# A change to a kernel

A Trainium2 kernel in Tile. Each change is traced through the code before it is run; then its result is given, and at the end why.

## The inputs

From the reference program:

~~~python
kernel_name = 'mk_prb_d1_jaxref_r4_f2f730'
~~~

The reference program's inputs, by name, type and shape:

~~~text
L0_attn_x: float32 [16, 512, 256]
L0_attn_Wq: float32 [256, 256]
L0_attn_Wk: float32 [256, 256]
L0_attn_Wv: float32 [256, 256]
L0_attn_Wo: float32 [256, 256]
L0_ffn_router_w: float32 [32, 256]
L0_ffn_router_bias: float32 [32]
L0_ffn_gate_w: float32 [32, 128, 256]
L0_ffn_up_w: float32 [32, 128, 256]
L0_ffn_down_w: float32 [32, 256, 128]
L0_ffn_sgate_w: float32 [512, 256]
L0_ffn_sup_w: float32 [512, 256]
L0_ffn_sdown_w: float32 [256, 512]
~~~

## The kernel

This version passes the check below.

~~~python
from contextlib import ExitStack
import numpy as np
import concourse.bass as bass
import concourse.tile as tile
from concourse import mybir
from concourse._compat import with_exitstack
from concourse.ap import dram_disjoint_views
from concourse.masks import make_identity
F32 = mybir.dt.float32
BF16 = mybir.dt.bfloat16
I32 = mybir.dt.int32
U32 = mybir.dt.uint32
AF = mybir.ActivationFunctionType
ALU = mybir.AluOpType
AX = mybir.AxisListType
PSUM = bass.MemoryType.PSUM
DRAM = bass.MemoryType.DRAM
P = 128
B, S, D = 16, 512, 256
NT = S // P
T = B * NT
NH, DH, HP = 16, 16, 32
NC = NH * HP // P
E, H, TOPK = 32, 128, 4
HS = H * TOPK
BLK = 256
BC = BLK // P
NBLK = (B * S * TOPK + E * (BLK - 1)) // BLK
KMAX = B * S // BLK
NVIEWS = 8
EPS = 1e-5
MASKED = -1e30
LOWEST = -3e38
ROPE_BASE = 10000.0
LAG = 8
ROUNDS = B * 2 * 10
BLOCKS_Q = [[(0, 3, 0)], [(0, 2, 0), (0, 0, 384)], [(0, 1, 0), (1, 1, 256)], [(1, 3, 0)], [(1, 2, 0), (1, 0, 384)]]
BLOCKS_K = [[(0, 0, 0)], [(0, 1, 0), (0, 3, 384)], [(0, 2, 0), (1, 2, 256)], [(1, 0, 0)], [(1, 1, 0), (1, 3, 384)]]
PLACE_K = {(c, k): (j, col) for j, blocks in enumerate(BLOCKS_K) for c, k, col in blocks}
SCATTER_EVERY = 4
R_MOE = 66
R_LAST = 250
EARLY_SHARED = 26
@with_exitstack
def block_kernel(ctx: ExitStack, tc, x, wqkv, wo, rope, rw, rb, wexp, sg, su, sd, out):
    nc = tc.nc
    ctx.enter_context(tc.manual_schedule(engines={mybir.EngineType.PE}))
    const = ctx.enter_context(tc.tile_pool(name="const", bufs=1))
    dram = ctx.enter_context(tc.tile_pool(name="dram", bufs=1, space=DRAM))
    xs = dram.tile([NBLK * BLK, D], F32, tag="xs", name="xs")
    ys = dram.tile([NBLK * BLK, D], F32, tag="ys", name="ys")
    xn_d = dram.tile([B, P, NT, D], F32, tag="xn_d", name="xn_d")
    xt_d = dram.tile([B, P, 2, S], F32, tag="xt_d", name="xt_d")
    acc_d = dram.tile([B, 2, P, 2, D], F32, tag="acc_d", name="acc_d")
    ps_q = ctx.enter_context(tc.tile_pool(name="ps_q", bufs=1, space=PSUM))
    ps_k = ctx.enter_context(tc.tile_pool(name="ps_k", bufs=1, space=PSUM))
    ps_o = ctx.enter_context(tc.tile_pool(name="ps_o", bufs=1, space=PSUM))
    psum = ctx.enter_context(tc.tile_pool(name="psum", bufs=3, space=PSUM))
    x_v = x.rearrange("b (i p) d -> b p i d", p=P)
    out_v = out.rearrange("b (i p) d -> b p i d", p=P)
    xs_v = xs.rearrange("(n p c) d -> n p c d", p=P, c=BC)
    ys_v = ys.rearrange("(n p c) d -> n p c d", p=P, c=BC)
    ident = const.tile([P, P], F32, tag="ident", name="ident")
    make_identity(nc, ident)
    causal = const.tile([P, S], BF16, tag="causal", name="causal")
    nc.gpsimd.memset(causal, 0.0)
    nc.gpsimd.affine_select(
        out=causal[:, S - P :], in_=causal[:, S - P :], compare_op=ALU.is_ge, fill=MASKED, base=0,
        pattern=[[-1, P]], channel_multiplier=1,
    )
    junk = const.tile([P, S], BF16, tag="junk", name="junk")
    tri = const.tile([P, P], BF16, tag="tri", name="tri")
    ones = const.tile([P, P], BF16, tag="ones", name="ones")
    nc.gpsimd.memset(ones, 1.0)
    nc.gpsimd.affine_select(
        out=tri, in_=ones, compare_op=ALU.is_gt, fill=0.0, base=0,
        pattern=[[1, P]], channel_multiplier=-1,
    )
    rw_sb = const.tile([P, 2, E], F32, tag="rw", name="rw_sb")
    rb_sb = const.tile([P, E], F32, tag="rb", name="rb_sb")
    nc.scalar.dma_start(rw_sb, rw.rearrange("(c p) e -> p c e", p=P))
    nc.scalar.dma_start(rb_sb, rb.partition_broadcast(P))
    sg_sb = const.tile([P, 2, HS], F32, tag="sg", name="sg_sb")
    su_sb = const.tile([P, 2, HS], F32, tag="su", name="su_sb")
    sd_sb = const.tile([P, HS // P, D], F32, tag="sd", name="sd_sb")
    nc.scalar.dma_start(sg_sb, sg.rearrange("(c p) h -> p c h", p=P))
    nc.scalar.dma_start(su_sb, su.rearrange("(c p) h -> p c h", p=P))
    nc.scalar.dma_start(sd_sb, sd.rearrange("(c p) d -> p c d", p=P))
    wqkv_sb = const.tile([P, 2, 3 * D], F32, tag="wqkv", name="wqkv_sb")
    wo_sb = const.tile([P, 2, D], F32, tag="wo", name="wo_sb")
    rope_sb = const.tile([P, NT, 2, DH // 2], F32, tag="rope", name="rope_sb")
    nc.scalar.dma_start(wqkv_sb, wqkv.rearrange("(c p) e -> p c e", p=P))
    nc.scalar.dma_start(wo_sb, wo.rearrange("(c p) e -> p c e", p=P))
    nc.scalar.dma_start(rope_sb, rope.rearrange("(i p) s e -> p i s e", p=P))
    pos = const.tile([P, T, TOPK], I32, tag="pos", name="pos")
    wtop = const.tile([P, T, TOPK], F32, tag="wtop", name="wtop")
    widx = const.tile([P, NBLK], I32, tag="widx", name="widx")
    def bank(shape, name):
        return psum.tile(shape, F32, tag="m", name=name)
    added, open_sums, hooks = {}, set(), {}
    def sum_so_far(b, i2):
        while (b, i2) in open_sums:
            hooks["go_on"]((b, i2))
        open_sums.add((b, i2))
        return acc_d[b, i2] if added.get((b, i2)) else x_v[b][:, 2 * i2 : 2 * i2 + 2, :]
    def sum_to(b, i2):
        open_sums.discard((b, i2))
        n = added[b, i2] = added.get((b, i2), 0) + 1
        return acc_d[b, i2] if n < 3 else out_v[b][:, 2 * i2 : 2 * i2 + 2, :]
    def shared_steps(pool, b, i2, xt=None, xr=None):
        name = f"{b}_{i2}"
        hold = {"xt": xt, "xr": xr}
        def load():
            if hold["xt"] is None:
                hold["xt"] = pool.tile([P, 2, 2 * P], F32, tag="sxt", name=f"sxt_{name}", bufs=3)
                nc.sync.dma_start(hold["xt"], xt_d[b][:, :, 2 * i2 * P : 2 * (i2 + 1) * P])
        def gate_up(m):
            if m == 0:
                hold["h"] = pool.tile([P, HS // P, 2 * P], F32, tag="hs", name=f"hs_{name}", bufs=2)
            ps = bank([P, 2, 2 * P], f"psgu_{name}_{m}")
            for u, w in ((0, sg_sb), (1, su_sb)):
                for c in range(2):
                    nc.tensor.matmul(
                        ps[:, u, :], lhsT=w[:, c, m * P : (m + 1) * P], rhs=hold["xt"][:, c, :],
                        start=(c == 0), stop=(c == 1),
                    )
            glu(pool, hold["h"][:, m, :], ps, f"s{name}_{m}")
        def down():
            if hold["xr"] is None:
                hold["xr"] = pool.tile([P, 2, D], F32, tag="sxr", name=f"sxr_{name}", bufs=3)
                nc.sync.dma_start(hold["xr"], sum_so_far(b, i2))
            ps = hold["py"] = bank([P, 2, D], f"psd_{name}")
            down_half(0)
        def down_half(il):
            for m in range(HS // P):
                nc.tensor.matmul(
                    hold["py"][:, il, :], lhsT=hold["h"][:, m, il * P : (il + 1) * P],
                    rhs=sd_sb[:, m, :], start=(m == 0), stop=(m == HS // P - 1),
                )
            if il == 1:
                nc.vector.tensor_tensor(hold["xr"], hold["xr"], hold["py"], ALU.add)
                nc.sync.dma_start(sum_to(b, i2), hold["xr"])
        return (
            load,
            [lambda m=m: gate_up(m) for m in range(HS // P)],
            [down, lambda: down_half(1)],
        )
    def glu(pool, dst, ps, name):
        th = pool.tile([P, 2 * P], F32, tag="th", name=f"th_{name}", bufs=3)
        nc.scalar.activation(th, ps[:, 0, :], AF.Tanh, scale=0.5)
        gs = pool.tile([P, 2 * P], F32, tag="gs", name=f"gs_{name}", bufs=3)
        nc.vector.scalar_tensor_tensor(gs, th, 1.0, ps[:, 0, :], ALU.add, ALU.mult)
        nc.vector.scalar_tensor_tensor(dst, gs, 0.5, ps[:, 1, :], ALU.mult, ALU.mult)
    early = ctx.enter_context(ExitStack())
    epool = early.enter_context(tc.tile_pool(name="early", bufs=2, side="right"))
    with ExitStack() as phase:
        big = phase.enter_context(tc.tile_pool(name="route", bufs=1))
        work = phase.enter_context(tc.tile_pool(name="lnwork", bufs=3))
        top8 = big.tile([P, T, 8], F32, tag="top8", name="top8")
        hot = big.tile([P, T, TOPK, E], BF16, tag="hot", name="hot")
        posr = big.tile([P, T, TOPK], F32, tag="posr", name="posr")
        cum = [big.tile([P, E], BF16, tag=f"cum{k}", name=f"cum{k}") for k in range(2)]
        nc.gpsimd.memset(cum[0], 0.0)
        power = big.tile([P, NT], F32, tag="power", name="power")
        nc.gpsimd.memset(power, -0.5)
        iota_e = big.tile([P, E], F32, tag="iota_e", name="iota_e")
        nc.gpsimd.iota(
            iota_e, pattern=[[1, E]], base=0, channel_multiplier=0,
            allow_small_or_imprecise_dtypes=True,
        )
        zero = big.tile([P, 8 * D], F32, tag="zero", name="zero")
        nc.vector.memset(zero, 0.0)
        zeros = list(range(0, NBLK, 4))
        xin, xts, chosen, before = {}, {}, {}, {}
        def load(b):
            xin[b] = work.tile([P, NT, D], F32, tag="xin", name=f"xin_{b}", bufs=6)
            nc.sync.dma_start(xin[b], x_v[b])
        def clear(b):
            for n in zeros[b * len(zeros) // B : (b + 1) * len(zeros) // B]:
                m = min(4, NBLK - n)
                nc.sync.dma_start(
                    xs[n * BLK : (n + m) * BLK, :].rearrange("(p r) d -> p (r d)", p=P),
                    zero[:, : m * BC * D],
                )
        def norm(b):
            bn = work.tile([P, NT, 6], F32, tag="bn", name=f"bn_{b}")
            mv = work.tile([P, NT, 2], F32, tag="mv", name=f"mv_{b}")
            for i in range(NT):
                nc.vector.bn_stats(bn[:, i, :], xin[b][:, i, :])
                nc.vector.bn_aggr(mv[:, i, :], bn[:, i, :])
            rs = work.tile([P, NT], F32, tag="rs", name=f"rs_{b}")
            nc.gpsimd.tensor_scalar_add(rs, mv[:, :, 1], EPS)
            nc.gpsimd.tensor_tensor(rs, rs, power, ALU.pow)
            xn = work.tile([P, NT, D], F32, tag="xn", name=f"xn_{b}")
            for i in range(NT):
                nc.gpsimd.tensor_scalar(
                    xn[:, i, :], xin[b][:, i, :], mv[:, i, 0:1], rs[:, i : i + 1],
                    ALU.subtract, ALU.mult,
                )
            nc.sync.dma_start(xn_d[b], xn)
            return xn
        def turn(b, xn):
            pool, tag = ((ps_q, "q"), (ps_k, "k"))[b % 2]
            pt = pool.tile([P, 2, S], F32, tag=tag, name=f"ptx_{b}")
            for c in range(2):
                for i in range(NT):
                    nc.tensor.transpose(
                        pt[:, c, i * P : (i + 1) * P], xn[:, i, c * P : (c + 1) * P], ident
                    )
            xts[b] = work.tile([P, 2, S], F32, tag="xt", name=f"xt_{b}")
            nc.scalar.copy(xts[b], pt)
            nc.sync.dma_start(xt_d[b], xts[b])
        def route(b):
            ts = slice(b * NT, (b + 1) * NT)
            pl = bank([P, NT, E], f"pl_{b}")
            for i in range(NT):
                for c in range(2):
                    nc.tensor.matmul(
                        pl[:, i, :], lhsT=xts[b][:, c, i * P : (i + 1) * P], rhs=rw_sb[:, c, :],
                        start=(c == 0), stop=(c == 1),
                    )
            lg = work.tile([P, NT, E], F32, tag="lg", name=f"lg_{b}")
            nc.vector.tensor_tensor(
                lg, pl, rb_sb.unsqueeze(1).to_broadcast([P, NT, E]), ALU.add
            )
            idx8 = work.tile([P, NT, 8], U32, tag="idx8", name=f"idx8_{b}")
            for i in range(NT):
                nc.vector.max(top8[:, b * NT + i, :], lg[:, i, :])
                nc.vector.max_index(idx8[:, i, :], top8[:, b * NT + i, :], lg[:, i, :])
            idxf = work.tile([P, NT, TOPK], F32, tag="idxf", name=f"idxf_{b}")
            nc.vector.tensor_copy(idxf, idx8[:, :, :TOPK])
            nc.vector.tensor_tensor(
                hot[:, ts, :, :],
                idxf.unsqueeze(3).to_broadcast([P, NT, TOPK, E]),
                iota_e.unsqueeze(1).unsqueeze(1).to_broadcast([P, NT, TOPK, E]),
                ALU.is_equal,
            )
            two = work.tile([P, NT, 2, E], BF16, tag="two", name=f"two_{b}")
            nc.gpsimd.tensor_tensor(two, hot[:, ts, 0:2, :], hot[:, ts, 2:4, :], ALU.add)
            ch = chosen[b] = work.tile([P, NT, E], BF16, tag="chosen", name=f"chosen_{b}")
            nc.gpsimd.tensor_tensor(ch, two[:, :, 0, :], two[:, :, 1, :], ALU.add)
            bf = before[b] = work.tile([P, NT, E], BF16, tag="before", name=f"before_{b}")
            nc.gpsimd.tensor_copy(bf[:, 0, :], cum[b % 2])
            for i in range(NT):
                nc.gpsimd.tensor_tensor(
                    bf[:, i + 1, :] if i + 1 < NT else cum[(b + 1) % 2],
                    bf[:, i, :], ch[:, i, :], ALU.add,
                )
        def rank(b):
            ts = slice(b * NT, (b + 1) * NT)
            pr = bank([P, NT, E], f"pr_{b}")
            nc.tensor.matmul(pr, lhsT=tri, rhs=chosen[b], start=True, stop=False)
            nc.tensor.matmul(pr, lhsT=ones, rhs=before[b], start=False, stop=True)
            picked = work.tile([P, NT, TOPK, E], F32, tag="picked", name=f"picked_{b}", bufs=2)
            nc.vector.tensor_tensor(
                picked, hot[:, ts, :, :], pr.unsqueeze(2).to_broadcast([P, NT, TOPK, E]), ALU.mult
            )
            nc.vector.tensor_reduce(posr[:, ts, :], picked, AX.X, ALU.add)
        xns, steps = {}, {}
        for b in range(3):
            load(b)
        for it in range(B + 3):
            if it + 3 < B:
                load(it + 3)
            if it < B:
                xns[it] = norm(it)
                clear(it)
            gu, dn = [], []
            if 2 <= it < B + 2:
                b = it - 2
                steps[b] = shared_steps(epool, b, 0, xts[b][:, :, : 2 * P], xin[b][:, 0:2, :])
                gu = steps[b][1]
            if it >= 3:
                dn = steps.pop(it - 3)[2]
            if gu:
                gu[0]()
            if 1 <= it < B + 1:
                turn(it - 1, xns.pop(it - 1))
            if dn:
                dn[0]()
            if gu:
                gu[1]()
            if dn:
                dn[1]()
            if gu:
                gu[2]()
            if 1 <= it < B + 1:
                route(it - 1)
            if 2 <= it < B + 2:
                rank(it - 2)
            if gu:
                gu[3]()
        pc = bank([P, E], "pc")
        nc.tensor.matmul(pc, lhsT=ones, rhs=cum[B % 2], start=True, stop=True)
        total = big.tile([P, E], F32, tag="total", name="total")
        nc.vector.tensor_copy(total, pc)
        iota_k = big.tile([P, KMAX], F32, tag="iota_k", name="iota_k")
        nc.gpsimd.iota(
            iota_k, pattern=[[BLK, KMAX]], base=0, channel_multiplier=0,
            allow_small_or_imprecise_dtypes=True,
        )
        over = big.tile([P, E, KMAX], F32, tag="over", name="over")
        nc.vector.tensor_tensor(
            over,
            total.unsqueeze(2).to_broadcast([P, E, KMAX]),
            iota_k.unsqueeze(1).to_broadcast([P, E, KMAX]),
            ALU.is_gt,
        )
        nblk = big.tile([P, E], F32, tag="nblk", name="nblk")
        nc.vector.tensor_reduce(nblk, over, AX.X, ALU.add)
        ends = [big.tile([P, E], F32, tag=f"ends{k}", name=f"ends{k}") for k in range(2)]
        nc.vector.tensor_copy(ends[0], nblk)
        end, nxt = ends
        step = 1
        while step < E:
            nc.vector.tensor_copy(nxt[:, :step], end[:, :step])
            nc.vector.tensor_tensor(nxt[:, step:], end[:, step:], end[:, : E - step], ALU.add)
            end, nxt = nxt, end
            step *= 2
        first = big.tile([P, E], BF16, tag="first", name="first")
        nc.vector.tensor_tensor(first, end, nblk, ALU.subtract)
        q = T // 4
        for k in range(4):
            ts = slice(k * q, (k + 1) * q)
            fp = work.tile([P, q * TOPK, E], BF16, tag="fp", name=f"fp{k}", bufs=2)
            nc.vector.tensor_tensor(
                fp, hot[:, ts, :, :].rearrange("p t j e -> p (t j) e"),
                first.unsqueeze(1).to_broadcast([P, q * TOPK, E]), ALU.mult,
            )
            fb = work.tile([P, q * TOPK], F32, tag="fb", name=f"fb{k}", bufs=2)
            nc.vector.tensor_reduce(fb, fp, AX.X, ALU.add)
            nc.vector.scalar_tensor_tensor(
                fb, fb, float(BLK), posr[:, ts, :].rearrange("p t j -> p (t j)"),
                ALU.mult, ALU.add,
            )
            nc.vector.tensor_copy(pos[:, ts, :].rearrange("p t j -> p (t j)"), fb)
        nc.vector.tensor_tensor(
            wtop, top8[:, :, 0:TOPK], top8[:, :, 0:1].to_broadcast([P, T, TOPK]), ALU.subtract
        )
        nc.scalar.activation(wtop, wtop, AF.Exp)
        ssum = big.tile([P, T], F32, tag="ssum", name="ssum")
        nc.vector.tensor_reduce(ssum, wtop, AX.X, ALU.add)
        nc.vector.tensor_scalar_max(ssum, ssum, 1e-12)
        nc.vector.reciprocal(ssum, ssum)
        nc.vector.tensor_tensor(
            wtop, wtop, ssum.unsqueeze(2).to_broadcast([P, T, TOPK]), ALU.mult
        )
        iota_b = big.tile([P, NBLK], F32, tag="iota_b", name="iota_b")
        nc.gpsimd.iota(
            iota_b, pattern=[[1, NBLK]], base=0, channel_multiplier=0,
            allow_small_or_imprecise_dtypes=True,
        )
        iota_p = big.tile([P, 1], F32, tag="iota_p", name="iota_p")
        nc.gpsimd.iota(
            iota_p, pattern=[[0, 1]], base=0, channel_multiplier=1,
            allow_small_or_imprecise_dtypes=True,
        )
        bexp = big.tile([P, NBLK], F32, tag="bexp", name="bexp")
        third = NBLK // 3
        for k in range(3):
            bs = slice(k * third, (k + 1) * third)
            past = work.tile([P, third, E], F32, tag="past", name=f"past{k}", bufs=1)
            nc.vector.tensor_tensor(
                past,
                end.unsqueeze(1).to_broadcast([P, third, E]),
                iota_b[:, bs].unsqueeze(2).to_broadcast([P, third, E]),
                ALU.is_le,
            )
            nc.vector.tensor_reduce(bexp[:, bs], past, AX.X, ALU.add)
        nc.vector.tensor_scalar(bexp, bexp, float(E - 1), float(P), ALU.min, ALU.mult)
        nc.vector.tensor_scalar_add(bexp, bexp, iota_p)
        nc.vector.tensor_copy(widx, bexp)
    def interleaved_shared(pool, halves):
        made = [shared_steps(pool, *half) for half in halves]
        out = []
        for n in range(len(made) + 1):
            dn = made[n - 1][2] if n else []
            gu = made[n][1] if n < len(made) else []
            if gu:
                def begin(n=n):
                    for m in (0, 1) if n == 0 else (n + 1,):
                        if m < len(made):
                            made[m][0]()
                    made[n][1][0]()
                out.append((1.7, begin))
                out.append((1.7, gu[1]))
            if dn:
                out.append((1.7, dn[0]))
            if gu:
                out.append((1.7, gu[2]))
            if dn:
                out.append((1.7, dn[1]))
            if gu:
                out.append((1.7, gu[3]))
        return out
    def expert_steps(pool):
        w, xb, xt, ht = {}, {}, {}, {}
        def fetch(n):
            w[n] = pool.tile([P, 3 * D], F32, tag="w", name=f"w_{n}", bufs=5)
            nc.gpsimd.indirect_dma_start(
                out=w[n], out_offset=None, in_=wexp,
                in_offset=bass.IndirectOffsetOnAxis(ap=widx[:, n : n + 1], axis=0),
            )
            xb[n] = pool.tile([P, BC, D], F32, tag="xb", name=f"xb_{n}", bufs=5)
            nc.sync.dma_start(xb[n], xs_v[n])
        def turned(n):
            pt = bank([P, 2, BLK], f"pxt_{n}")
            rows = xb.pop(n)
            for c in range(BC):
                for dc in range(2):
                    nc.tensor.transpose(
                        pt[:, dc, c * P : (c + 1) * P], rows[:, c, dc * P : (dc + 1) * P], ident
                    )
            xt[n] = pool.tile([P, 2, BLK], F32, tag="xbt", name=f"xbt_{n}", bufs=3)
            nc.scalar.copy(xt[n], pt)
        def gate_up(n):
            pg = bank([P, 2, BLK], f"pg_{n}")
            rows = xt.pop(n)
            for u in range(2):
                for dc in range(2):
                    at = (2 * u + dc) * H
                    nc.tensor.matmul(
                        pg[:, u, :], lhsT=w[n][:, at : at + H], rhs=rows[:, dc, :],
                        start=(dc == 0), stop=(dc == 1),
                    )
            ht[n] = pool.tile([P, BLK], F32, tag="ht", name=f"ht_{n}", bufs=3)
            glu(pool, ht[n], pg, f"e{n}")
        def down(n):
            py = bank([P, BC, D], f"py_{n}")
            h = ht.pop(n)
            for c in range(BC):
                nc.tensor.matmul(
                    py[:, c, :], lhsT=h[:, c * P : (c + 1) * P], rhs=w[n][:, 2 * D :],
                    start=True, stop=True,
                )
            w.pop(n)
            yb = pool.tile([P, BC, D], F32, tag="yb", name=f"yb_{n}", bufs=3)
            nc.scalar.copy(yb, py)
            nc.sync.dma_start(ys_v[n], yb)
        def step(n):
            if n == -2:
                for k in range(3):
                    fetch(k)
            elif 0 <= n + 3 < NBLK and n >= 0:
                fetch(n + 3)
            if 0 <= n < NBLK:
                gate_up(n)
            if 0 <= n + 2 < NBLK:
                turned(n + 2)
            if 0 <= n - 1 < NBLK:
                down(n - 1)
        return [(3.0, lambda n=n: step(n)) for n in range(-2, NBLK + 1)]
    def combine_steps(pool):
        xr = {}
        def step(b, i):
            t = b * NT + i
            i2, il = divmod(i, 2)
            if il == 0:
                xr[b, i2] = pool.tile([P, 2, D], F32, tag="cxr", name=f"cxr_{b}_{i2}", bufs=3)
                nc.sync.dma_start(xr[b, i2], sum_so_far(b, i2))
            yg = pool.tile([P, TOPK, D], F32, tag="yg", name=f"yg_{t}", bufs=4)
            for j in range(TOPK):
                nc.gpsimd.indirect_dma_start(
                    out=yg[:, j, :], out_offset=None, in_=ys,
                    in_offset=bass.IndirectOffsetOnAxis(ap=pos[:, t, j : j + 1], axis=0),
                )
            for j in range(TOPK):
                nc.vector.scalar_tensor_tensor(
                    xr[b, i2][:, il, :], yg[:, j, :], wtop[:, t, j : j + 1], xr[b, i2][:, il, :],
                    ALU.mult, ALU.add,
                )
            if il == 1:
                nc.sync.dma_start(sum_to(b, i2), xr.pop((b, i2)))
        return [((b, i // 2), lambda b=b, i=i: step(b, i)) for b in range(B) for i in range(NT)]
    with ExitStack() as phase:
        fixed = phase.enter_context(tc.tile_pool(name="afix", bufs=1))
        work = phase.enter_context(tc.tile_pool(name="awork", bufs=2))
        qk = [fixed.tile([P, 2 * NH, HP], F32, tag=f"qk{i}", name=f"qk{i}") for i in range(2)]
        for i in range(2):
            nc.gpsimd.memset(qk[i], 0.0)
            nc.gpsimd.memset(qk[i][:, NH:, DH : DH + 1], -1.0)
        va = [
            [fixed.tile([P, NH, HP], F32, tag=f"va{s}{i}", name=f"va{s}{i}") for i in range(NT)]
            for s in range(2)
        ]
        for s in range(2):
            for i in range(NT):
                nc.gpsimd.memset(va[s][i], 0.0)
                nc.gpsimd.memset(va[s][i][:, :, DH : DH + 1], 1.0)
        top = [
            [fixed.tile([P, P], F32, tag=f"top{c}{i}", name=f"top{c}{i}") for i in range(NT)]
            for c in range(2)
        ]
        for c in range(2):
            for i in range(NT):
                nc.gpsimd.memset(top[c][i], 0.0)
        xts, kts, qts, ots, oTs, pes = {}, {}, {}, {}, {}, {}
        def fetch(b):
            xts[b] = work.tile([P, 2, S], F32, tag="xt", name=f"axt_{b}", bufs=1)
            nc.sync.dma_start(xts[b], xt_d[b])
        def project(b, i):
            if i == 0:
                kts[b] = work.tile([P, NC, S], F32, tag="kt", name=f"kt_{b}")
                qts[b] = work.tile([P, NC, S], F32, tag="qt", name=f"qt_{b}")
            tok = slice(i * P, (i + 1) * P)
            pqk = bank([P, 2 * D], f"pqk_{b}_{i}")
            for c in range(2):
                nc.tensor.matmul(
                    pqk, lhsT=xts[b][:, c, tok], rhs=wqkv_sb[:, c, : 2 * D],
                    start=(c == 0), stop=(c == 1),
                )
            pv = bank([P, D], f"pv_{b}_{i}")
            for c in range(2):
                nc.tensor.matmul(
                    pv, lhsT=xts[b][:, c, tok], rhs=wqkv_sb[:, c, 2 * D :],
                    start=(c == 0), stop=(c == 1),
                )
            nc.scalar.copy(va[b % 2][i][:, :, :DH], pv.rearrange("p (h e) -> p h e", e=DH))
            half = DH // 2
            pq3 = pqk.rearrange("p (a e) -> p a e", e=half)
            tcos = work.tile([P, 4 * NH, half], F32, tag="tcos", name=f"tcos_{b}_{i}", bufs=1)
            tsin = work.tile([P, 4 * NH, half], F32, tag="tsin", name=f"tsin_{b}_{i}", bufs=1)
            for dst, s in ((tcos, 0), (tsin, 1)):
                nc.vector.tensor_tensor(
                    dst, pq3,
                    rope_sb[:, i, s, :].unsqueeze(1).to_broadcast([P, 4 * NH, half]),
                    ALU.mult,
                )
            c4 = tcos.rearrange("p (h s) e -> p h s e", s=2)
            s4 = tsin.rearrange("p (h s) e -> p h s e", s=2)
            nc.vector.tensor_tensor(
                qk[i % 2][:, :, :half], c4[:, :, 0, :], s4[:, :, 1, :], ALU.subtract
            )
            nc.vector.tensor_tensor(
                qk[i % 2][:, :, half:DH], c4[:, :, 1, :], s4[:, :, 0, :], ALU.add
            )
        def turn(b, i):
            tok = slice(i * P, (i + 1) * P)
            for dst, h0 in ((qts[b], 0), (kts[b], NH)):
                pt = bank([P, NC, P], f"pt_{b}_{i}_{h0}")
                for c in range(NC):
                    nc.tensor.transpose(
                        pt[:, c, :],
                        qk[i % 2][:, h0 + 4 * c : h0 + 4 * c + 4, :].rearrange("p h e -> p (h e)"),
                        ident,
                    )
                nc.scalar.copy(dst[:, :, tok], pt)
        def scores(r):
            jobs = []
            if r < ROUNDS:
                b, s = divmod(r, 20)
                p, s = divmod(s, 10)
                g0 = 0 if s % 2 == 0 else 2
                sq = ps_q.tile([P, 2, S], F32, tag="q", name=f"sq_{r}")
                jobs.append([
                    (sq[:, h, col : col + (i + 1) * P],
                     qts[b][(g0 + h) * HP : (g0 + h) * HP + DH, 2 * p + c, i * P : (i + 1) * P],
                     kts[b][(g0 + h) * HP : (g0 + h) * HP + DH, 2 * p + c, : (i + 1) * P])
                    for c, i, col in BLOCKS_Q[s // 2] for h in range(2)
                ])
            if r >= LAG:
                bk, sk = divmod(r - LAG, 20)
                pk, sk = divmod(sk, 10)
                k0 = 2 if sk % 2 == 0 else 0
                st = ps_k.tile([P, 2, S], F32, tag="k", name=f"sk_{r}")
                jobs.append([
                    (st[:, h, col : col + S - k * P],
                     kts[bk][(k0 + h) * HP : (k0 + h) * HP + DH + 1, 2 * pk + c, k * P : (k + 1) * P],
                     qts[bk][(k0 + h) * HP : (k0 + h) * HP + DH + 1, 2 * pk + c, k * P :])
                    for c, k, col in BLOCKS_K[sk // 2] for h in range(2)
                ])
            for n in range(max(len(job) for job in jobs)):
                for job in jobs:
                    if n < len(job):
                        dst, lhsT, rhs = job[n]
                        nc.tensor.matmul(dst, lhsT=lhsT, rhs=rhs, start=True, stop=True)
            if r < ROUNDS:
                for c, i, col in BLOCKS_Q[s // 2]:
                    n = (i + 1) * P
                    for h in range(2):
                        at = (g0 + h) * HP + DH
                        nc.vector.tensor_tensor_reduce(
                            out=junk[:, :n], in0=sq[:, h, col : col + n], in1=causal[:, S - n :],
                            scale=1.0, scalar=LOWEST, op0=ALU.add, op1=ALU.max,
                            accum_out=top[c][i][:, at : at + 1],
                        )
            if r >= LAG:
                j = sk // 2
                pe = work.tile([P, 2, S], F32, tag="pe", name=f"pe_{r}", bufs=8)
                nc.scalar.activation(pe, st, AF.Exp, scale=DH ** -0.5)
                for _, _, col in BLOCKS_K[j]:
                    diag = pe[:, :, col : col + P]
                    nc.gpsimd.affine_select(
                        out=diag, in_=diag, compare_op=ALU.is_ge, fill=0.0, base=0,
                        pattern=[[0, 2], [1, P]], channel_multiplier=-1,
                    )
                pes[bk, pk, j, k0 // 2] = pe
        def maxima(b, p, c):
            pt = bank([P, S], f"pm_{b}_{p}_{c}")
            for i in range(NT):
                nc.tensor.transpose(pt[:, i * P : (i + 1) * P], top[c][i], ident)
            dst = qts[b][:, 2 * p + c, :]
            nc.vector.tensor_tensor(dst, dst, pt, ALU.add)
        pos_o = {}
        def values(b, p, c):
            po = ps_o.tile([P, S], F32, tag="o", name=f"po_{b}_{p}_{c}")
            for k in range(NT):
                j, col = PLACE_K[c, k]
                for g in range(4):
                    nc.tensor.matmul(
                        po[g * HP : (g + 1) * HP, k * P :],
                        lhsT=va[b % 2][k][:, 8 * p + 4 * c + g, :],
                        rhs=pes[b, p, j, g // 2][:, g % 2, col : col + S - k * P],
                        start=(k == 0), stop=(k == NT - 1), skip_group_check=True,
                    )
            oc = work.tile([P, S], F32, tag="oc", name=f"oc_{b}_{p}_{c}")
            nc.scalar.copy(oc, po)
            pos_o[b, p, c] = oc
        def normalized(b, p, c):
            oc = pos_o.pop((b, p, c))
            if c == 0:
                ots[b, p] = work.tile([P, NT, P], F32, tag="ot", name=f"ot_{b}_{p}")
            pt = bank([P, NT, P], f"pot_{b}_{p}_{c}")
            for i in range(NT):
                nc.tensor.transpose(pt[:, i, :], oc[:, i * P : (i + 1) * P], ident)
            p4 = pt.rearrange("p i (g e) -> p i g e", e=HP)
            rs = work.tile([P, NT, 4], F32, tag="rs", name=f"rs_{b}_{p}_{c}")
            nc.vector.reciprocal(rs, p4[:, :, :, DH])
            nc.vector.tensor_tensor(
                ots[b, p][:, :, 4 * c * DH : 4 * (c + 1) * DH].rearrange(
                    "p i (g e) -> p i g e", e=DH
                ),
                p4[:, :, :, :DH],
                rs.unsqueeze(3).to_broadcast([P, NT, 4, DH]),
                ALU.mult,
            )
        def turned(b, p):
            ot = ots.pop((b, p))
            pt = bank([P, S], f"pto_{b}_{p}")
            for i in range(NT):
                nc.tensor.transpose(pt[:, i * P : (i + 1) * P], ot[:, i, :], ident)
            oTs[b, p] = work.tile([P, S], F32, tag="oT", name=f"oT_{b}_{p}", bufs=3)
            nc.scalar.copy(oTs[b, p], pt)
        def finish(b, i2):
            xr = work.tile([P, 2, D], F32, tag="xr", name=f"xr_{b}_{i2}")
            nc.sync.dma_start(xr, sum_so_far(b, i2))
            pa = bank([P, 2, D], f"pa_{b}_{i2}")
            for il in range(2):
                i = 2 * i2 + il
                for c in range(2):
                    nc.tensor.matmul(
                        pa[:, il, :], lhsT=oTs[b, c][:, i * P : (i + 1) * P], rhs=wo_sb[:, c, :],
                        start=(c == 0), stop=(c == 1),
                    )
            nc.vector.tensor_tensor(xr, xr, pa, ALU.add)
            nc.sync.dma_start(sum_to(b, i2), xr)
        events = {}
        def at(r, cost, step):
            events.setdefault(r, []).append((cost, step))
        for b in range(B):
            for p in range(2):
                r = 20 * b + 10 * p
                at(r + 6, 0.43, lambda b=b, p=p: maxima(b, p, 0))
                at(r + 10, 0.43, lambda b=b, p=p: maxima(b, p, 1))
                for c, rv in ((0, r + 14), (1, r + 18)):
                    at(rv, 2.3, lambda b=b, p=p, c=c: values(b, p, c))
                    at(rv + 1, 0.43, lambda b=b, p=p, c=c: normalized(b, p, c))
                at(r + 20, 0.43, lambda b=b, p=p: turned(b, p))
            for i2 in range(2):
                at(20 * b + 31 + i2, 1.7, lambda b=b, i2=i2: finish(b, i2))
            if b + 1 < B:
                at(20 * b + 6, 0.0, lambda b=b: fetch(b + 1))
                for i in range(NT):
                    at(20 * b + 9 + 2 * i, 2.6, lambda b=b, i=i: project(b + 1, i))
                    at(20 * b + 10 + 2 * i, 0.9, lambda b=b, i=i: turn(b + 1, i))
        views = dram_disjoint_views(xs, NVIEWS)
        def scatter(b, part):
            if part == 0:
                rows[b] = epool.tile([P, NT, D], F32, tag="rows", name=f"rows_{b}", bufs=3)
                nc.sync.dma_start(rows[b], xn_d[b])
                return
            i = part - 1
            for j in range(TOPK):
                t = b * NT + i
                nc.gpsimd.indirect_dma_start(
                    out=views[(t * TOPK + j) % NVIEWS],
                    out_offset=bass.IndirectOffsetOnAxis(ap=pos[:, t, j : j + 1], axis=0),
                    in_=rows[b][:, i, :],
                    in_offset=None,
                )
        rows = {}
        for b in range(B):
            at(max(0, SCATTER_EVERY * (b - 1)), 0.0, lambda b=b: scatter(b, 0))
            for i in range(NT):
                at(SCATTER_EVERY * b + i * SCATTER_EVERY // NT, 0.0, lambda b=b, i=i: scatter(b, i + 1))
        halves = [(b, 1) for b in range(B)]
        n1 = EARLY_SHARED - B
        fill = interleaved_shared(epool, halves[:n1])
        fetch(0)
        done = 0
        for i in range(NT):
            project(0, i)
            for cost, step in fill[:2]:
                step()
            del fill[:2]
            turn(0, i)
        state = {"stage": 0, "fill": fill, "owed": 0.0, "pool": None, "combine": [], "half": None}
        def combine():
            if state["combine"]:
                key, step = state["combine"][0]
                if key not in open_sums or state["half"] == key:
                    del state["combine"][0]
                    state["half"] = None if state["half"] else key
                    step()
        def go_on(key):
            if state["half"] == key:
                combine()
            else:
                state["fill"].pop(0)[1]()
        hooks["go_on"] = go_on
        def begin(stage, r):
            for _, step in state["fill"]:
                step()
            (early if stage == 1 else state["pool"]).close()
            state["pool"] = ExitStack()
            pool = state["pool"].enter_context(
                tc.tile_pool(name=f"fill{stage}", bufs=2, side="right")
            )
            if stage == 1:
                state["fill"] = expert_steps(pool)
            else:
                state["fill"] = interleaved_shared(pool, halves[n1:])
                state["combine"] = combine_steps(pool)
            state["stage"] = stage
        last = ROUNDS + LAG + 6
        spent_until = {0: R_MOE, 1: R_LAST, 2: ROUNDS}
        busy = {r: sum(c for c, _ in events.get(r, [])) + 1.25 for r in range(last + 4)}
        for r in range(last + 4):
            if state["stage"] == 0 and r == R_MOE:
                begin(1, r)
            if state["stage"] == 1 and r == R_LAST:
                begin(2, r)
            if r < ROUNDS + LAG:
                scores(r)
            left = sum(c for c, _ in state["fill"])
            until = spent_until[state["stage"]]
            if r < until:
                level = (left + state["owed"] + sum(busy[k] for k in range(r, until))) / (until - r)
                state["owed"] = level - busy[r]
            else:
                state["owed"] = 1e9
            spent = 0.0
            todo = list(events.get(r, []))
            while state["fill"] and spent + state["fill"][0][0] / 2 < state["owed"]:
                cost, step = state["fill"].pop(0)
                step()
                spent += cost
                if todo:
                    todo.pop(0)[1]()
            state["owed"] = 0.0
            for _, step in todo:
                step()
            if state["stage"] == 2:
                for _ in range(2 * T if r >= ROUNDS - 4 else 1):
                    combine()
        state["pool"].close()
def kernel(**inputs):
    import concourse.bacc as bacc
    from concourse.bass_utils import run_bass_kernel_spmd
    given = {k: np.asarray(v) for k, v in inputs.items()}
    def heads_first(name):
        return given[name].transpose(0, 2, 1).reshape(E, 2, P, H).transpose(0, 2, 1, 3).reshape(E, P, D)
    inv = (1.0 / ROPE_BASE ** (np.arange(0, DH, 2, dtype=np.float32) / DH)).astype(np.float32)
    angle = np.outer(np.arange(S, dtype=np.float32), inv)
    arrays = {
        "x": given["L0_attn_x"],
        "wqkv": np.concatenate([given[f"L0_attn_W{c}"].T for c in "qkv"], axis=1),
        "wo": given["L0_attn_Wo"].T,
        "rope": np.stack([np.cos(angle), np.sin(angle)], axis=1).astype(np.float32),
        "rw": given["L0_ffn_router_w"].T,
        "rb": given["L0_ffn_router_bias"],
        "wexp": np.concatenate(
            [
                heads_first("L0_ffn_gate_w"),
                heads_first("L0_ffn_up_w"),
                given["L0_ffn_down_w"].transpose(0, 2, 1),
            ],
            axis=2,
        ).reshape(E * P, 3 * D),
        "sg": given["L0_ffn_sgate_w"].T,
        "su": given["L0_ffn_sup_w"].T,
        "sd": given["L0_ffn_sdown_w"].T,
    }
    arrays = {f"in_{k}": np.ascontiguousarray(v) for k, v in arrays.items()}
    nc = bacc.Bacc("TRN2", target_bir_lowering=False, num_devices=1)
    args = [
        nc.dram_tensor(k, v.shape, mybir.dt.from_np(v.dtype), kind="ExternalInput").ap()
        for k, v in arrays.items()
    ]
    out = nc.dram_tensor("out", (B, S, D), F32, kind="ExternalOutput").ap()
    with tile.TileContext(nc) as tc:
        block_kernel(tc, *args, out)
    return run_bass_kernel_spmd(nc, [arrays], core_ids=[0]).results[0]["out"]
~~~

## The check

Each version is built for the chip and then run in the instruction-level simulator with its race detector on. The run must end, and the outputs must be finite and agree with the reference within bounds. A version can fail by a data race, a semaphore race, a deadlock, NaN or inf, wrong values, a read of memory that it has not written, or a refusal by the build. The simulator fills memory that was never written with NaN and refuses most reads of bytes that still belong to an earlier tile. Tile gives a tile its slot at its first write; tiles of one tag take their slots in the order in which the code first writes them, while other ready work may be reordered; a deadlock over slots is found when the kernel is built. The race detector takes semaphore waits and drains, with what follows from them, as order. Queue order serves between TensorE's matmuls and transposes, except in the row-tile case below; on another engine it does not order a compute instruction's write after an earlier compute instruction's read, whatever the distance. It also counts as data races, when nothing orders them, two engines on one PSUM bank and 32-partition quadrant, reads included; two matmuls from different row tiles of one tiling mode into one bank and quadrant; and two Pool instructions in which different Q7 cores both read or both write the same 16 partitions, the cores being counted from each operand's start partition. A wait on an engine's compute instruction covers its earlier compute instructions. Most reads of SBUF or PSUM bytes last written under another tensor's name are refused, padding included.

## Change 1, to the kernel above

~~~diff
--- before.py
+++ after.py
@@ -44,7 +44,7 @@
 @with_exitstack
 def block_kernel(ctx: ExitStack, tc, x, wqkv, wo, rope, rw, rb, wexp, sg, su, sd, out):
     nc = tc.nc
-    ctx.enter_context(tc.manual_schedule(engines={mybir.EngineType.PE}))
+    ctx.enter_context(tc.manual_schedule())
     const = ctx.enter_context(tc.tile_pool(name="const", bufs=1))
     dram = ctx.enter_context(tc.tile_pool(name="dram", bufs=1, space=DRAM))
     xs = dram.tile([NBLK * BLK, D], F32, tag="xs", name="xs")
@@ -97,24 +97,33 @@
     widx = const.tile([P, NBLK], I32, tag="widx", name="widx")
     def bank(shape, name):
         return psum.tile(shape, F32, tag="m", name=name)
-    added, open_sums, hooks = {}, set(), {}
+    added, open_sums, hooks, stores = {}, set(), {}, {}
     def sum_so_far(b, i2):
         while (b, i2) in open_sums:
             hooks["go_on"]((b, i2))
         open_sums.add((b, i2))
         return acc_d[b, i2] if added.get((b, i2)) else x_v[b][:, 2 * i2 : 2 * i2 + 2, :]
-    def sum_to(b, i2):
+    def store_sum(b, i2, tile):
+        stores[b, i2] = tile
+    def issue_store(b, i2):
+        n = added[b, i2] = added.get((b, i2), 0) + 1
         open_sums.discard((b, i2))
-        n = added[b, i2] = added.get((b, i2), 0) + 1
-        return acc_d[b, i2] if n < 3 else out_v[b][:, 2 * i2 : 2 * i2 + 2, :]
+        nc.sync.dma_start(
+            acc_d[b, i2] if n < 3 else out_v[b][:, 2 * i2 : 2 * i2 + 2, :], stores.pop((b, i2))
+        )
+    def issue_stores():
+        for key in list(stores):
+            issue_store(*key)
     def shared_steps(pool, b, i2, xt=None, xr=None):
         name = f"{b}_{i2}"
         hold = {"xt": xt, "xr": xr}
         def load():
-            if hold["xt"] is None:
-                hold["xt"] = pool.tile([P, 2, 2 * P], F32, tag="sxt", name=f"sxt_{name}", bufs=3)
-                nc.sync.dma_start(hold["xt"], xt_d[b][:, :, 2 * i2 * P : 2 * (i2 + 1) * P])
+            hold["xt"] = pool.tile([P, 2, 2 * P], F32, tag="sxt", name=f"sxt_{name}", bufs=3)
+            nc.sync.dma_start(hold["xt"], xt_d[b][:, :, 2 * i2 * P : 2 * (i2 + 1) * P])
         def gate_up(m):
+            if m == 2 and hold["xr"] is None:
+                hold["xr"] = pool.tile([P, 2, D], F32, tag="sxr", name=f"sxr_{name}", bufs=3)
+                nc.sync.dma_start(hold["xr"], sum_so_far(b, i2))
             if m == 0:
                 hold["h"] = pool.tile([P, HS // P, 2 * P], F32, tag="hs", name=f"hs_{name}", bufs=2)
             ps = bank([P, 2, 2 * P], f"psgu_{name}_{m}")
@@ -126,10 +135,7 @@
                     )
             glu(pool, hold["h"][:, m, :], ps, f"s{name}_{m}")
         def down():
-            if hold["xr"] is None:
-                hold["xr"] = pool.tile([P, 2, D], F32, tag="sxr", name=f"sxr_{name}", bufs=3)
-                nc.sync.dma_start(hold["xr"], sum_so_far(b, i2))
-            ps = hold["py"] = bank([P, 2, D], f"psd_{name}")
+            hold["py"] = bank([P, 2, D], f"psd_{name}")
             down_half(0)
         def down_half(il):
             for m in range(HS // P):
@@ -139,7 +145,7 @@
                 )
             if il == 1:
                 nc.vector.tensor_tensor(hold["xr"], hold["xr"], hold["py"], ALU.add)
-                nc.sync.dma_start(sum_to(b, i2), hold["xr"])
+                store_sum(b, i2, hold["xr"])
         return (
             load,
             [lambda m=m: gate_up(m) for m in range(HS // P)],
@@ -209,7 +215,7 @@
                     )
             xts[b] = work.tile([P, 2, S], F32, tag="xt", name=f"xt_{b}")
             nc.scalar.copy(xts[b], pt)
-            nc.sync.dma_start(xt_d[b], xts[b])
+            nc.scalar.dma_start(xt_d[b], xts[b])
         def route(b):
             ts = slice(b * NT, (b + 1) * NT)
             pl = bank([P, NT, E], f"pl_{b}")
@@ -272,6 +278,7 @@
                 gu = steps[b][1]
             if it >= 3:
                 dn = steps.pop(it - 3)[2]
+            issue_stores()
             if gu:
                 gu[0]()
             if 1 <= it < B + 1:
@@ -436,7 +443,7 @@
             w.pop(n)
             yb = pool.tile([P, BC, D], F32, tag="yb", name=f"yb_{n}", bufs=3)
             nc.scalar.copy(yb, py)
-            nc.sync.dma_start(ys_v[n], yb)
+            nc.scalar.dma_start(ys_v[n], yb)
         def step(n):
             if n == -2:
                 for k in range(3):
@@ -451,27 +458,38 @@
                 down(n - 1)
         return [(3.0, lambda n=n: step(n)) for n in range(-2, NBLK + 1)]
     def combine_steps(pool):
-        xr = {}
+        xr, gathered = {}, []
         def step(b, i):
-            t = b * NT + i
+            if b == B:
+                add(*gathered.pop(0))
+                return
             i2, il = divmod(i, 2)
             if il == 0:
                 xr[b, i2] = pool.tile([P, 2, D], F32, tag="cxr", name=f"cxr_{b}_{i2}", bufs=3)
                 nc.sync.dma_start(xr[b, i2], sum_so_far(b, i2))
+            if gathered:
+                add(*gathered.pop(0))
+            t = b * NT + i
             yg = pool.tile([P, TOPK, D], F32, tag="yg", name=f"yg_{t}", bufs=4)
             for j in range(TOPK):
                 nc.gpsimd.indirect_dma_start(
                     out=yg[:, j, :], out_offset=None, in_=ys,
                     in_offset=bass.IndirectOffsetOnAxis(ap=pos[:, t, j : j + 1], axis=0),
                 )
+            gathered.append((b, i, yg))
+        def add(b, i, yg):
+            t = b * NT + i
+            i2, il = divmod(i, 2)
             for j in range(TOPK):
                 nc.vector.scalar_tensor_tensor(
                     xr[b, i2][:, il, :], yg[:, j, :], wtop[:, t, j : j + 1], xr[b, i2][:, il, :],
                     ALU.mult, ALU.add,
                 )
             if il == 1:
-                nc.sync.dma_start(sum_to(b, i2), xr.pop((b, i2)))
-        return [((b, i // 2), lambda b=b, i=i: step(b, i)) for b in range(B) for i in range(NT)]
+                store_sum(b, i2, xr.pop((b, i2)))
+        return [((b, i // 2), lambda b=b, i=i: step(b, i)) for b in range(B) for i in range(NT)] + [
+            ((B, 0), lambda: step(B, 0))
+        ]
     with ExitStack() as phase:
         fixed = phase.enter_context(tc.tile_pool(name="afix", bufs=1))
         work = phase.enter_context(tc.tile_pool(name="awork", bufs=2))
@@ -494,7 +512,7 @@
         for c in range(2):
             for i in range(NT):
                 nc.gpsimd.memset(top[c][i], 0.0)
-        xts, kts, qts, ots, oTs, pes = {}, {}, {}, {}, {}, {}
+        xts, kts, qts, ots, oTs, pes, xrs = {}, {}, {}, {}, {}, {}, {}
         def fetch(b):
             xts[b] = work.tile([P, 2, S], F32, tag="xt", name=f"axt_{b}", bufs=1)
             nc.sync.dma_start(xts[b], xt_d[b])
@@ -641,9 +659,11 @@
                 nc.tensor.transpose(pt[:, i * P : (i + 1) * P], ot[:, i, :], ident)
             oTs[b, p] = work.tile([P, S], F32, tag="oT", name=f"oT_{b}_{p}", bufs=3)
             nc.scalar.copy(oTs[b, p], pt)
+        def before_finish(b, i2):
+            xrs[b, i2] = work.tile([P, 2, D], F32, tag="xr", name=f"xr_{b}_{i2}")
+            nc.sync.dma_start(xrs[b, i2], sum_so_far(b, i2))
         def finish(b, i2):
-            xr = work.tile([P, 2, D], F32, tag="xr", name=f"xr_{b}_{i2}")
-            nc.sync.dma_start(xr, sum_so_far(b, i2))
+            xr = xrs.pop((b, i2))
             pa = bank([P, 2, D], f"pa_{b}_{i2}")
             for il in range(2):
                 i = 2 * i2 + il
@@ -653,7 +673,7 @@
                         start=(c == 0), stop=(c == 1),
                     )
             nc.vector.tensor_tensor(xr, xr, pa, ALU.add)
-            nc.sync.dma_start(sum_to(b, i2), xr)
+            store_sum(b, i2, xr)
         events = {}
         def at(r, cost, step):
             events.setdefault(r, []).append((cost, step))
@@ -667,6 +687,7 @@
                     at(rv + 1, 0.43, lambda b=b, p=p, c=c: normalized(b, p, c))
                 at(r + 20, 0.43, lambda b=b, p=p: turned(b, p))
             for i2 in range(2):
+                at(20 * b + 29 + i2, 0.0, lambda b=b, i2=i2: before_finish(b, i2))
                 at(20 * b + 31 + i2, 1.7, lambda b=b, i2=i2: finish(b, i2))
             if b + 1 < B:
                 at(20 * b + 6, 0.0, lambda b=b: fetch(b + 1))
@@ -677,7 +698,7 @@
         def scatter(b, part):
             if part == 0:
                 rows[b] = epool.tile([P, NT, D], F32, tag="rows", name=f"rows_{b}", bufs=3)
-                nc.sync.dma_start(rows[b], xn_d[b])
+                nc.gpsimd.dma_start(rows[b], xn_d[b])
                 return
             i = part - 1
             for j in range(TOPK):
@@ -704,7 +725,7 @@
                 step()
             del fill[:2]
             turn(0, i)
-        state = {"stage": 0, "fill": fill, "owed": 0.0, "pool": None, "combine": [], "half": None}
+        state = {"stage": 0, "fill": fill, "pool": None, "combine": [], "half": None}
         def combine():
             if state["combine"]:
                 key, step = state["combine"][0]
@@ -713,14 +734,17 @@
                     state["half"] = None if state["half"] else key
                     step()
         def go_on(key):
-            if state["half"] == key:
+            if key in stores:
+                issue_store(*key)
+            elif state["half"] == key or not state["fill"]:
                 combine()
             else:
                 state["fill"].pop(0)[1]()
         hooks["go_on"] = go_on
-        def begin(stage, r):
+        def begin(stage):
             for _, step in state["fill"]:
                 step()
+            issue_stores()
             (early if stage == 1 else state["pool"]).close()
             state["pool"] = ExitStack()
             pool = state["pool"].enter_context(
@@ -732,37 +756,34 @@
                 state["fill"] = interleaved_shared(pool, halves[n1:])
                 state["combine"] = combine_steps(pool)
             state["stage"] = stage
-        last = ROUNDS + LAG + 6
-        spent_until = {0: R_MOE, 1: R_LAST, 2: ROUNDS}
-        busy = {r: sum(c for c, _ in events.get(r, [])) + 1.25 for r in range(last + 4)}
-        for r in range(last + 4):
-            if state["stage"] == 0 and r == R_MOE:
-                begin(1, r)
-            if state["stage"] == 1 and r == R_LAST:
-                begin(2, r)
+        last = ROUNDS + LAG + 10
+        busy = [sum(c for c, _ in events.get(r, [])) + 1.3 * (r < ROUNDS + LAG) for r in range(last)]
+        bounds = {0: 0, R_MOE: 1, R_LAST: 2}
+        ends = {0: R_MOE, 1: R_LAST, 2: ROUNDS}
+        for r in range(last):
+            if r in bounds:
+                if r:
+                    begin(bounds[r])
+                until = ends[bounds[r]]
+                level = (sum(c for c, _ in state["fill"]) + sum(busy[r:until])) / (until - r)
+                owed = 0.0
             if r < ROUNDS + LAG:
                 scores(r)
-            left = sum(c for c, _ in state["fill"])
-            until = spent_until[state["stage"]]
-            if r < until:
-                level = (left + state["owed"] + sum(busy[k] for k in range(r, until))) / (until - r)
-                state["owed"] = level - busy[r]
-            else:
-                state["owed"] = 1e9
-            spent = 0.0
+            issue_stores()
+            owed = owed + level - busy[r] if r < ROUNDS else 1e9
             todo = list(events.get(r, []))
-            while state["fill"] and spent + state["fill"][0][0] / 2 < state["owed"]:
+            while state["fill"] and owed > state["fill"][0][0] / 2:
                 cost, step = state["fill"].pop(0)
                 step()
-                spent += cost
+                owed -= cost
                 if todo:
                     todo.pop(0)[1]()
-            state["owed"] = 0.0
             for _, step in todo:
                 step()
             if state["stage"] == 2:
-                for _ in range(2 * T if r >= ROUNDS - 4 else 1):
+                for _ in range(3 * T if r >= ROUNDS - 4 else 1):
                     combine()
+        issue_stores()
         state["pool"].close()
 def kernel(**inputs):
     import concourse.bacc as bacc
~~~

### Trace

1. Hunks in the diff's order.
 - `manual_schedule(engines={PE})` becomes `manual_schedule()`: every engine's issue order, the sync queue included.
 - `sum_to` becomes `store_sum`, `issue_store` and `issue_stores`, with the dict `stores`. This touches `added`, `open_sums`, and DRAM `acc_d` and `out`.
 - `load()` loses its None guard (tag `sxt`). The `sxr` load moves from `down` to `gate_up(2)`.
 - `down_half(1)` defers its store.
 - The store of `xt_d` moves to the scalar queue, and the prologue loop gains `issue_stores()`.
 - The store of `ys_v` moves to the scalar queue.
 - `combine_steps` adds one step late, with a 65th entry (tags `cxr`, `yg`).
 - `before_finish` loads `xr` two rounds ahead of `finish` (dict `xrs`).
 - The load of `rows` moves to gpsimd.
 - `go_on`, `begin` and the round loop are rewritten. `last` is 338.

2. The unguarded `load()`. Does it overwrite the xt passed in during the prologue? The prologue takes only `steps[b][1]` and `[2]`, never `[0]`. `interleaved_shared` calls `made[m][0]()` with xt None. In the prologue xr is `xin[b][:, 0:2, :]`, so the `m == 2` branch is skipped. Closed by those lines.

3. Manual order over all engines. The passing version fixed only TensorE; DMA triggers on sync could be moved past one another when ready. Now the sync queue keeps the written order, and an issuing sequencer performs its semaphore waits before it dispatches, so one blocked trigger holds all later ones. The Trainium skill's DMA page says the wait happens on the issuing sequencer, not on the DMA engines. Every sync DMA that waits for a slot must therefore have that slot's release fed by earlier sync work.

4. Tag `xin`, `bufs=6`, run by hand.
 - Before the loop: `load(0)`, `load(1)`, `load(2)`.
 - it=0: `load(3)`. it=1: `load(4)`. it=2: `load(5)`. Six slots are full.
 - it=2 also makes `steps[0]` with xr = `xin[0][:, 0:2, :]`.
 - it=3: the first statement is `if it + 3 < B: load(it + 3)`, so `load(6)` runs, the seventh tile. It needs the slot of `xin_0`.

5. When is `xin_0` last accessed? `norm(0)` reads it at it=0. At it=3, after `load(6)`, `dn = steps.pop(0)[2]` is taken. `dn[1]` runs `nc.vector.tensor_tensor(hold["xr"], hold["xr"], hold["py"], ALU.add)` into `xin_0`, then `store_sum(0, 0, xin_0 slice)`. The store is not issued there. The `issue_stores()` of it=3 has already passed with `stores` empty, so the DMA comes out at it=4, after `load(7)`, `norm(4)` and `clear(4)`.

6. Could another slot serve `load(6)`? `xin_1` is used by `dn` at it=4 and stored at it=5; `xin_2` is stored at it=6, and so on to `xin_5` at it=9. No release among the six precedes `load(6)` in sync order.

7. Resulting sync order: `load(6)`, store of xn_d[3], clear(3), `load(7)`, store of xn_d[4], clear(4), store of `xin_0` into `acc_d[0, 0]`. The release of `xin_0` depends on all its accessors, this last store included. `load(6)` waits for that release, and the store waits behind `load(6)` on the same queue. That is a cycle. Even with the old immediate store, `load(6)` would stand before it, since `dn[1]` is written later in it=3; the deferral only lengthens the gap. In the passing version the sync queue was not manual, so the store could be scheduled ahead of `load(6)`.

8. Is the same shape present in other prologue tags? `xt` has 3 buffers. `turn(3)` at it=4 writes `xt_3` and needs `xt_0`. That tile's readers are its `xt_d` store on scalar at it=1, `route(0)` at it=1, and the gate_up matmuls of `steps[0]` at it=2. All are earlier. `xn` (3 buffers): `norm(3)` at it=3 needs `xn_0`, which is transposed at it=1. Both are clean.

9. The attention `xr` tag (2 buffers). `before_finish(b, 0)` is at 20b+29 and `finish(b, 0)` at 20b+31, and its store goes out at the `issue_stores()` of 20b+32. The next `before_finish` for that slot comes at 20b+49. The order is good.

10. `cxr` (3 buffers) in the final burst. Combine runs once per round from 250, so rounds 250 to 315 give 66 chances for 65 entries. Few remain at ROUNDS-4 = 316 unless open keys blocked them, so a pile-up of unissued stores is unlikely. The 65th entry has key (B, 0), never open, and `add(*gathered.pop(0))` finds (15, 3). `state["half"]` is left set, harmlessly.

11. Sum ordering. `sum_so_far` spins while the key is open. `go_on` issues the pending store when `key in stores`, otherwise advances combine or fill. `issue_store` increments `added` before choosing between `acc_d` and `out_v`, so the third contribution goes to `out`. The prologue load and store of `acc_d[b, 0]` bypass `sum_so_far`, but x is already in `xin`, and `added` becomes 1. The values would be right.

12. Weighing. The `xin` cycle is structural: six slots, a seventh load written before any of the six can be released, and the releasing store later on the same queue whose order is now fixed. It arises in the first phase on every schedule, and the build would find it as a slot deadlock. The one uncertainty is whether a bare `manual_schedule()` includes the sync engine; dropping the engine set points to all engines. No race or wrong value was found that would come earlier. The forecast is a deadlock, met while building, at the load of `xin_6`.

Verdict before the run: it deadlocks (chance of passing: 10 in 100).

### Result

The version deadlocked.

~~~text
DeadlockException: Deadlock detected!
Tile xin_6_347 (needed by I-348, InstDMACopy from kernel.py::183) is waiting for a slot of tag 'xin' of pool 'lnwork' (bufs=6); all of that tag's slots are held by xin_0_134, xin_1_136, xin_2_138, xin_3_140, xin_4_163, xin_5_232.
Tile psgu_4_0_2_793 (needed by I-794, InstMatmult from kernel.py::132) is waiting for a slot of tag 'm' of pool 'psum' (bufs=3); all of that tag's slots are held by psd_3_0_773, psgu_4_0_0_751, psgu_4_0_1_778.
If the tiles on a line above must be live at the same time, raise bufs= for their tag or give some of them another tag.
  line 822, in kernel: with tile.TileContext(nc) as tc:
~~~

## Trying a fix

Steps 4 to 7 found it: `xin_6` faces six held slots. The `psgu_4_0_2` line follows: VectorE stands at `norm(6)`. Fully manual order requires eight slots. The same deferral leaves `xin_15`'s store pending past `lnwork`'s closing; `issue_stores()` after the loop mends that.

~~~diff
--- before.py
+++ after.py
@@ -180,5 +180,5 @@
         xin, xts, chosen, before = {}, {}, {}, {}
         def load(b):
-            xin[b] = work.tile([P, NT, D], F32, tag="xin", name=f"xin_{b}", bufs=6)
+            xin[b] = work.tile([P, NT, D], F32, tag="xin", name=f"xin_{b}", bufs=8)
             nc.sync.dma_start(xin[b], x_v[b])
         def clear(b):
@@ -298,4 +298,5 @@
             if gu:
                 gu[3]()
+        issue_stores()
         pc = bank([P, E], "pc")
         nc.tensor.matmul(pc, lhsT=ones, rhs=cum[B % 2], start=True, stop=True)
~~~

With eight slots, the load at iteration `it` takes the slot of tile `it - 5`, whose store was written at `it - 1`; that order has no cycle. Two more tiles cost 8 KiB per partition, for roughly 183 KiB in the prologue, within 208 KiB. The flush after the loop depends only on earlier work. The remaining risk is a later tag or a sum kept open in stage 2; counting the rounds found neither. Chance of passing: 83 in 100.

The patched version passed the check.

The run confirms that the two edits together pass; neither was tested alone, and the patched version was not run on a chip. The patch cures the fault for the check, keeps the manual order and the deferred stores, and gives up 8 KiB per partition. "Fully manual order requires eight slots" holds only with `load(it + 3)` where it stands: written after `issue_stores()`, it needs seven by the same count. The printed tiles of the prologue add up to about 178 KiB per partition (182,688 bytes), not 183 KiB, which is still within 208.

## Why change 1 failed

The rule is that a queue kept in written order must not hold a request for a slot ahead of the access that frees it, or ahead of anything that access waits for. It follows from the code, with step 3's wait on the issuing sequencer. Before the change only PE was manual, so the store could be scheduled ahead of the load.

A pool's closing asks the same: deferred accesses to its tiles belong before it. No run showed what the late store alone would do.

On a chip. The build stops while the instructions are being ordered, so no program exists and nothing reaches a chip.

The trace in hindsight. The forecast of the deadlock was right, and steps 4 to 7 decided it.

Step 3 asks too much in "must therefore have that slot's release fed by earlier sync work": a `sxt` slot is freed by matmuls. What is required is that the releasing accesses do not stand behind the waiting DMA, nor wait for anything that does.

Step 11 left a gap before "The values would be right": the last prologue add, into `xin_15`, comes at `it = 18`, after that iteration's `issue_stores()`, so the store stayed pending when `lnwork` closed.

Step 10's "a pile-up of unissued stores is unlikely" was a guess about how often open keys block `combine()`. The patched version passed with that burst unchanged. The message also bears out step 12's reading that a bare `manual_schedule()` includes sync: `psd_0_0` is no longer among the held banks, so the add into `xin_0` was done, and still its store did not pass `load(6)`.

To carry over. When a change fixes the issue order of a DMA queue or defers stores on it, check for each rotating tag that no access that frees a slot stands behind the request that needs it, either on the same queue or through what that access waits for. Check too that the last deferred store is issued before its pool closes.
